# Graph neighbour layer followed by a top-two mixture of experts

A Trainium2 kernel in raw Bass, and a series of changes to it. Each change is traced through the code, then its result is given.

The kernel first runs 18 pipelined graph steps over 16 row tiles: TensorE aggregates neighbour features from the normalised input held as F16 pairs `XH` and `XL`, and VectorE, ScalarE and GpSimd form the residual `x1`, the normalised rows in `hrow` and the gates. In the same steps the expert weights pass through `w_stage` and are split into F16 high and low parts, one weight block per row tile. Then 39 slot tiles run: GpSimd gathers rows into `xg`, TensorE turns them and multiplies by an expert's first and second weights, ScalarE applies the ReLU, VectorE splits the hidden values and forms `y32` and `yg`, and GpSimd scatter-adds `yg` into `out`. Many buffers have two halves chosen by `u`, and counting semaphores awaited by tile number order their reuse.

## The inputs

The reference program's inputs, by name, type and shape:

~~~text
x: float32 [2048, 256]
adj: int32 [2048, 2048]
L0_gnn_W_self: float32 [256, 256]
L0_gnn_b_self: float32 [256]
L0_gnn_W_nb: float32 [256, 256]
L0_gnn_b_nb: float32 [256]
L0_gnn_W_comb: float32 [512, 256]
L0_gnn_b_comb: float32 [256]
L0_ffn_gate_w: float32 [256, 8]
L0_ffn_gate_b: float32 [8]
L0_ffn_w1: float32 [8, 256, 1024]
L0_ffn_b1: float32 [8, 1024]
L0_ffn_w2: float32 [8, 1024, 256]
L0_ffn_b2: float32 [8, 256]
~~~

## The kernel

This version passes the check below. Parts that the changes do not touch are left out, as marked.

~~~python
from contextlib import ExitStack
import concourse.bass as bass
from concourse import mybir
F32 = mybir.dt.float32
F16 = mybir.dt.float16
BF16 = mybir.dt.bfloat16
I32 = mybir.dt.int32
U32 = mybir.dt.uint32
ALU = mybir.AluOpType
ACT = mybir.ActivationFunctionType
AX = mybir.AxisListType.X
RADD = bass.bass_isa.ReduceOp.add
AT = bass.IndirectOffsetOnAxis
P = 128
EPS = 1e-5
TOP_EXP = 15
def wait(eng, sem, value):
    if isinstance(value, int) and value <= 0:
        return
    eng.wait_ge(sem, value)
def gnn_moe_kernel(nc, x, adj, w_self, b_self, w_nb, b_nb, w_comb, b_comb,
                   gate_w, gate_b, w1, b1, w2, b2, out):
    N, D = x.shape
    E, _, I = w1.shape
    KD = D // P
    KI = I // P
    NT = N // P
    HJ = NT // 2
    SLOT_TILES = (2 * N + E * (P - 1)) // P
    BLOCKS = N // P
    ROW = D + 2
    assert NT == 2 * E and BLOCKS * E == P and KD == 2
    hrows = nc.dram_tensor("hrows", [N, ROW], F32, kind="Internal").ap()
    idtab = nc.dram_tensor("idtab", [P, P], I32, kind="Internal").ap()
    idtab_flat = idtab.rearrange("b (s a) -> (b s) a", a=1)
    with ExitStack() as ctx:
        def sb(name, shape, dt):
            return ctx.enter_context(nc.sbuf_tensor(name, shape, dt))
        def psum(name, shape, dt):
            return ctx.enter_context(nc.psum_tensor(name, shape, dt))
        def sem(name):
            return ctx.enter_context(nc.semaphore(name))
        W1H = sb("W1H", [P, E, KD, I], F16)
        W1L = sb("W1L", [P, E, KD, I], F16)
        W2S = sb("W2S", [P, E, KI, 2 * D], F16)
        XH = sb("XH", [P, NT, D + 2], F16)
        XL = sb("XL", [P, NT, D], F16)
        adj_rows = sb("adj_rows", [P, 2, N], BF16)
        w_stage = sb("w_stage", [P, 2, KD * I], F32)
        maskT = sb("maskT", [P, 2, NT, P], F16)
        scr1 = W1L[:, E // 2:E].rearrange("p e k i -> p (e k i)").bitcast(F32)
        scr2 = W2S[:, 3 * E // 4:E].rearrange("p e k i -> p (e k i)").bitcast(F32)
        x0 = scr2.rearrange("p (t d) -> p t d", d=D)
        raw_self = scr1[:, 0:512].rearrange("p (k d) -> p k d", k=KD)
        raw_nb = scr1[:, 512:1024].rearrange("p (k d) -> p k d", k=KD)
        raw_comb = scr1[:, 1024:2048].rearrange("p (k d) -> p k d", k=2 * KD)
        selfT = scr1[:, 2048:2560].rearrange("p (k d) -> p k d", k=KD)
        nbT = scr1[:, 2560:3072].rearrange("p (k d) -> p k d", k=KD)
        bias_cols = scr1[:, 3072:3584].rearrange("p (k m) -> p k m", k=2 * KD)
        NB = E * KI + 2 * KD
# ... lines 61 to 86 left out
        aggn = sb("aggn", [P, D], F32)
        cT = sb("cT", [P, 4, P], F32)
        pre = sb("pre", [P, D], F32)
        x1 = sb("x1", [P, 2, D], F32)
        h32 = sb("h32", [P, D], F32)
        hT = sb("hT", [P, KD, P], F32)
        hrow = sb("hrow", [P, 2, ROW], F32)
        deg = sb("deg", [P, 2], F32)
        rdeg = sb("rdeg", [P, 2], F32)
        st2 = sb("st2", [P, 6], F32)
        mv2 = sb("mv2", [P, 2, 2], F32)
        ve2 = sb("ve2", [P, 2], F32)
        rs2 = sb("rs2", [P, 2], F32)
# ... lines 100 to 160 left out
        tile_expert = sb("tile_expert", [1, SLOT_TILES], I32)
        ws_flat = w_stage[:].rearrange("p u n -> p (u n)")
        act32 = ws_flat[:, 0:KI * P].rearrange("p (c s) -> p c s", c=KI)
        hid_h = ws_flat[:, 1024:2048].bitcast(F16).rearrange("p (b c s) -> p b c s", b=2, c=KI)
        hid_l = ws_flat[:, 2048:3072].bitcast(F16).rearrange("p (b c s) -> p b c s", b=2, c=KI)
        b2_all = adj_rows[:].rearrange("p u n -> p (u n)").bitcast(F32).rearrange("p (e d) -> p e d", e=E)
        XL_flat = XL[:].rearrange("p t d -> p (t d)")
        mt_flat = maskT[:].rearrange("p u j s -> p (u j s)")
        xg = mt_flat[:, 0:4 * ROW].bitcast(F32).rearrange("p (b d) -> p b d", b=2)
        xgT = mt_flat[:, 2080:3104].rearrange("p (b j s) -> p b j s", b=2, j=4)
        yg = XL_flat[:, 0:1024].bitcast(F32).rearrange("p (b d) -> p b d", b=2)
        y32 = XL_flat[:, 1024:1536].bitcast(F32)
        gate = sb("gate", [P, SLOT_TILES], F32)
        bank = [psum(f"bank{i}", [P, 512], F32) for i in range(8)]
        mask_ps = [bank[i][:].bitcast(BF16).rearrange("p (j s) -> p j s", s=P) for i in range(2)]
        agg_ps = [bank[2], bank[3]]
        trx_ps = bank[4][:].rearrange("p (k s) -> p k s", s=P)
        pre_ps = bank[5][:, 0:D]
# ... lines 179 to 263 left out
        s_gt = sem("s_gt")
        s_mm1 = [sem("s_mm1A"), sem("s_mm1B")]
        s_act = [sem("s_actA"), sem("s_actB")]
        s_hidh = [sem("s_hidhA"), sem("s_hidhB")]
        s_hidl = [sem("s_hidlA"), sem("s_hidlB")]
        s_mm2 = sem("s_mm2")
        s_ylo = sem("s_ylo")
        s_y32 = sem("s_y32")
        s_yg = sem("s_yg")
        s_add = sem("s_add")
        x_t = x.rearrange("(t p) d -> t p d", p=P)
        out_t = out.rearrange("(t p) d -> t p d", p=P)
        adj_t = adj.rearrange("(t p) j -> t p j", p=P)
        hrows_t = hrows.rearrange("(t p) d -> t p d", p=P)
        w1_t = w1.rearrange("e (k p) i -> e p k i", p=P)
        w2_t = w2.rearrange("e (c p) d -> e p c d", p=P)
        def stage_w(u):
            return w_stage[:, u].rearrange("p (k i) -> p k i", k=KD if u == 0 else KI)
        def wsplit(u, e):
            if u == 0:
                hi, lo = W1H[:, e], W1L[:, e]
            else:
                hi, lo = W2S[:, e, :, 0:D], W2S[:, e, :, D:2 * D]
            return hi.rearrange("p a k i -> p (a k) i"), lo.rearrange("p a k i -> p (a k) i")
        LAST = NT + 1
        def graph_steps(eng, step):
            for s in range(4):
                step(s, s % 2, s // 2)
            with eng.Fori(0, NT // 2 - 3) as q:
                for u in range(2):
                    step(q * 2 + (4 + u), u, q + 2)
            for s in range(NT - 2, NT + 2):
                step(s, s % 2, s // 2)
        def is_step(s, lo, hi):
            return not isinstance(s, int) or lo <= s <= hi
        def slot_steps(eng, step):
            step(0, 0, 0)
            step(1, 1, 0)
            with eng.Fori(0, SLOT_TILES // 2 - 1) as q:
                for u in range(2):
                    step(q * 2 + (2 + u), u, q + 1)
            step(SLOT_TILES - 1, 0, SLOT_TILES // 2)
# ... lines 306 to 308 left out
        def _(sp):
# ... lines 310 to 313 left out
            sp.dma_start(raw_comb, w_comb.rearrange("(k p) d -> p k d", p=P)).then_inc(s_wcomb, 16)
            sp.dma_start(b_rows[E * KI:E * KI + KD, :], b_self.rearrange("(k p) -> k p", p=P)).then_inc(s_small, 16)
            sp.dma_start(b_rows[E * KI + KD:NB, :], b_nb.rearrange("(k p) -> k p", p=P)).then_inc(s_small, 16)
            sp.dma_start(bias[:], b_comb.partition_broadcast(P)).then_inc(s_small, 16)
            sp.dma_start(gw[:], gate_w.rearrange("(k p) e -> p k e", p=P)).then_inc(s_small, 16)
            sp.dma_start(gb[:], gate_b.partition_broadcast(P)).then_inc(s_small, 16)
            sp.dma_start(b_rows[0:E * KI, :], b1.rearrange("e (c p) -> (e c) p", p=P)).then_inc(s_small, 16)
            def load_w(i, u, k):
                src = w1_t if u == 0 else w2_t
                e = k
                sp.dma_start(stage_w(u), src[bass.ds(e, 1)].rearrange("a p k i -> p (a k) i")).then_inc(s_w[u], 16)
            load_w(0, 0, 0)
            load_w(1, 1, 0)
            def step(s, u, k):
                if is_step(s, 0, NT - 1):
                    wait(sp, s_h, s - 1)
                    wait(sp, s_x1st[u], 16 * k)
                    sp.dma_start(x1[:, u], x_t[bass.ds(s, 1)].rearrange("t p d -> p (t d)")).then_inc(s_x[u], 16)
                if is_step(s, 1, NT - 2):
                    wait(sp, s_wlo, s)
                    load_w(s + 1, 1 - u, k + u)
                if is_step(s, 1, NT):
                    wait(sp, s_x1, s)
                    sp.dma_start(out_t[bass.ds(s - 1, 1)].rearrange("t p d -> p (t d)"), x1[:, 1 - u]).then_inc(s_x1st[1 - u], 16)
                if is_step(s, 2, LAST):
                    wait(sp, s_hlo, s - 1)
                    wait(sp, s_meta, s - 1)
                    sp.dma_start(hrows_t[bass.ds(s - 2, 1)].rearrange("t p d -> p (t d)"), hrow[:, u]).then_inc(s_hst[u], 16)
# ... lines 342 to 345 left out
        def _(pool):
# ... lines 347 to 352 left out
            def load_adj(s, u):
                pool.dma_start(adj_rows[:, u], adj_t[bass.ds(s, 1)].rearrange("t p j -> p (t j)")).then_inc(s_adj[u], 16)
            load_adj(0, 0)
            load_adj(1, 1)
# ... lines 357 to 364 left out
            pool.memset(minus_half[:], -0.5).then_inc(s_const, 1)
            pool.iota(iota_e[:], pattern=[[1, E]], base=0, channel_multiplier=0, allow_small_or_imprecise_dtypes=True).then_inc(s_const, 1)
            pool.iota(expert_base[:], pattern=[[N, E]], base=0, channel_multiplier=0, allow_small_or_imprecise_dtypes=True).then_inc(s_const, 1)
            pool.iota(expert_blk[:], pattern=[[BLOCKS, E]], base=0, channel_multiplier=0, allow_small_or_imprecise_dtypes=True).then_inc(s_const, 1)
            pool.iota(iota_p[:], pattern=[[0, 1]], base=0, channel_multiplier=1, allow_small_or_imprecise_dtypes=True).then_inc(s_const, 1)
            pool.iota(iota_f[:], pattern=[[1, P]], base=0, channel_multiplier=0, allow_small_or_imprecise_dtypes=True).then_inc(s_const, 1)
            pool.iota(slot_ids[:].rearrange("p (t c) -> p t c", c=2), pattern=[[2 * P, NT], [1, 2]], base=0, channel_multiplier=2).then_inc(s_const, 1)
            pool.wait_ge(s_const, 14)
# ... lines 373 to 379 left out
            def step(s, u, k):
                if is_step(s, 2, LAST):
                    wait(pool, s_hst[u], 16 * (k - 1))
                    pool.nop(nofuse=True)
                    wait(pool, s_h, s - 1)
                    pool.nop(nofuse=True)
                    halves = hrow[:, u, 0:D].bitcast(F16)
                    pool.tensor_copy(halves[:, 0:D], h32[:]).then_inc(s_hhi, 1)
                    wait(pool, s_hhi, s - 1)
                    pool.nop(nofuse=True)
                    pool.tensor_tensor(halves[:, D:2 * D], h32[:], halves[:, 0:D], ALU.subtract).then_inc(s_hlo, 1)
                if is_step(s, 0, NT - 1):
                    wait(pool, s_ct, s)
                    pool.nop(nofuse=True)
                    src_h = XH[:, bass.ds(s, 1), 0:D].rearrange("p a d -> p (a d)")
                    src_l = XL[:, bass.ds(s, 1), :].rearrange("p a d -> p (a d)")
                    pool.tensor_tensor(x32[:], src_h, src_l, ALU.add).then_inc(s_x32, 1)
                if is_step(s, 0, NT - 3):
                    wait(pool, s_tr[1], s + 1)
                    pool.nop(nofuse=True)
                    load_adj(s + 2, u)
                if is_step(s, 0, NT - 1):
                    wait(pool, s_sq, s + 1)
                    pool.nop(nofuse=True)
                    pool.partition_all_reduce(fro_now[:, u:u + 1], ssq[:, u:u + 1], P, RADD).then_inc(s_fro, 1)
                if is_step(s, 1, NT):
                    wait(pool, s_ve, s)
                    pool.nop(nofuse=True)
                    pool.tensor_tensor(rs2[:, 1 - u:2 - u], ve2[:, 1 - u:2 - u], minus_half[:, 0:1], ALU.pow).then_inc(s_rs, 1)
                if is_step(s, 2, LAST):
                    wait(pool, s_dest, s - 1)
                    pool.nop(nofuse=True)
                    pool.tensor_copy(ids_now[:, u], slot_ids[:, bass.ds((s - 2) * 2, 2)]).then_inc(s_idn, 1)
                    wait(pool, s_idn, s - 1)
                    pool.nop(nofuse=True)
                    for c in range(2):
                        pool.indirect_dma_start(out=idtab_flat, out_offset=AT(ap=dest_i[:, u, c:c + 1], axis=0),
                                                in_=ids_now[:, u, c:c + 1], in_offset=None).then_inc(s_idst[u], 16)
# ... lines 418 to 421 left out
            pool.indirect_dma_start(out=ids[0:SLOT_TILES, :], out_offset=None, in_=idtab,
                                    in_offset=AT(ap=blk_i[0:SLOT_TILES, 0:1], axis=0)).then_inc(s_ids, 16)
            for u in range(2):
                pool.wait_ge(s_hst[u], 16 * (NT // 2))
                pool.wait_ge(s_x1st[u], 16 * (NT // 2))
            pool.wait_ge(s_table, 1)
            def gather(t, u):
                pool.tensor_copy(src_now[:, u:u + 1], tile_src[:, bass.ds(t, 1)]).then_inc(s_src, 1)
                wait(pool, s_src, t + 1)
                pool.nop(nofuse=True)
                pool.indirect_dma_start(out=xg[:, u], out_offset=None, in_=hrows,
                                        in_offset=AT(ap=src_now[:, u:u + 1], axis=0)).then_inc(s_xg[u], 16)
            gather(0, 0)
            gather(1, 1)
            def scatter(t, u):
                pool.tensor_copy(dst_now[:, u:u + 1], tile_dst[:, bass.ds(t, 1)]).then_inc(s_dst, 1)
                wait(pool, s_dst, t + 1)
                pool.nop(nofuse=True)
                wait(pool, s_yg, t + 1)
                pool.nop(nofuse=True)
                wait(pool, s_add, 16 * t)
                pool.nop(nofuse=True)
                pool.indirect_dma_start(out=out, out_offset=AT(ap=dst_now[:, u:u + 1], axis=0),
                                        in_=yg[:, u], in_offset=None, bounds_check=N - 1, oob_is_err=False,
                                        compute_op=ALU.add).then_inc(s_add, 16)
            def step(t, u, k):
                if is_step(t, 0, SLOT_TILES - 3):
                    wait(pool, s_wsel, t + 1)
                    pool.nop(nofuse=True)
                    wait(pool, s_xgT, t + 1)
                    pool.nop(nofuse=True)
                    gather(t + 2, u)
                if is_step(t, 1, SLOT_TILES):
                    scatter(t - 1, 1 - u)
            step(0, 0, 0)
            step(1, 1, 0)
            with pool.Fori(0, SLOT_TILES // 2 - 2) as q:
                for u in range(2):
                    step(q * 2 + (2 + u), u, q + 1)
            for t in range(SLOT_TILES - 3, SLOT_TILES + 1):
                step(t, t % 2, t // 2)
            pool.wait_ge(s_add, 16 * SLOT_TILES)
        @block.scalar
        def _(act):
            act.wait_ge(s_const, 6)
            for i, (src, dst) in enumerate(((bank[2], selfT), (bank[3], nbT))):
                act.wait_ge(s_setT, i + 1)
                act.activation(dst, src[:].rearrange("p (k d) -> p k d", k=KD), ACT.Copy).then_inc(s_setTc, 1)
            for i, (src, dst) in enumerate(((bank[4], ws_prod), (bank[5], wn_prod))):
                act.wait_ge(s_setP, i + 1)
                act.activation(dst[:], src[:].rearrange("p (k d) -> p k d", k=KD), ACT.Copy).then_inc(s_setPc, 1)
            for g in range(4):
                act.wait_ge(s_xn, g + 1)
                act.activation(XH[:, 4 * g:4 * g + 4, 0:D], x0[:, 4 * g:4 * g + 4], ACT.Copy).then_inc(s_xh, 1)
            def step(s, u, k):
                if is_step(s, 1, NT):
                    wait(act, s_rdeg, s)
                    wait(act, s_ct, s - 1)
                    act.activation(aggn[:], agg_ps[1 - u][:, 0:D], ACT.Copy, scale=rdeg[:, 1 - u:2 - u]).then_inc(s_aggn, 1)
                    wait(act, s_ct, s)
                    wait(act, s_pre, s - 1)
                    act.activation(cT[:], trx_ps, ACT.Copy).then_inc(s_ctc, 1)
                if is_step(s, 2, LAST):
                    wait(act, s_ht, s - 1)
                    wait(act, s_lg, s - 2)
                    act.activation(hT[:], hT_ps, ACT.Copy).then_inc(s_htc, 1)
                if is_step(s, 0, NT - 1):
                    hi, _ = wsplit(u, bass.ds(k, 1))
                    wait(act, s_w[u], 16 * (k + 1))
                    wait(act, s_fro, s - 1)
                    act.activation(hi, stage_w(u), ACT.Square, accum_out=ssq[:, u:u + 1]).then_inc(s_sq, 1)
                if is_step(s, 2, LAST):
                    wait(act, s_shift, s - 1)
                    act.activation(pexp[:], lshift[:], ACT.Exp, accum_out=psum_e[:]).then_inc(s_pexp, 1)
                    wait(act, s_vdiff, s - 1)
                    act.activation(ediff[:], vdiff[:], ACT.Exp).then_inc(s_ediff, 1)
                if is_step(s, 0, NT - 1):
                    wait(act, s_scale, s + 1)
                    act.activation(hi, stage_w(u), ACT.Copy,
                                   scale=w_scale[:, bass.ds(s, 1)].bitcast(F32)).then_inc(s_whi, 1)
            graph_steps(act, step)
            act.wait_ge(s_param, 1)
            act.wait_ge(s_wlo, NT)
            act.wait_ge(s_table, 1)
            def step(t, u, k):
                e = act.value_load(tile_expert[0:1, bass.ds(t, 1)], min_val=0, max_val=E - 1)
                for half in range(2):
                    wait(act, s_mm1[half], t + 1)
                    wait(act, s_hidl[half], t)
                    for c in range(4 * half, 4 * half + 4):
                        src = bank[1 + 2 * u + half][:, (c % 4) * P:(c % 4 + 1) * P]
                        ins = act.activation(act32[:, c], src, ACT.Relu, scale=scaleA[:, bass.ds(e, 1)],
                                             bias=biasA[:, bass.ds(e, 1), c:c + 1].rearrange("p a c -> p (a c)"))
                    ins.then_inc(s_act[half], 1)
            slot_steps(act, step)
        @block.vector
        def _(dve):
# ... lines 519 to 528 left out
            dve.wait_ge(s_set, n)
            dve.tensor_scalar(ln_ve[:], ln_mv[:, :, 1], EPS, None, ALU.add).then_inc(s_set, 1)
            n += 1
            dve.wait_ge(s_b1T, 1)
# ... lines 533 to 535 left out
            for i in range(2 * KD):
                dve.tensor_scalar(bias_cols[:, i], ones_b[:], bT[:, E * KI + i:E * KI + i + 1], None, ALU.mult).then_inc(s_bcols, 1)
            dve.wait_ge(s_rstd, 1)
            for g in range(4):
# ... lines 540 to 549 left out
            dve.wait_ge(s_setP, 3)
            dve.tensor_tensor(bias[:], bank[6][:, 0:D], bias[:], ALU.add).then_inc(s_bias, 1)
            dve.tensor_tensor(b1sq, bT[:, 0:E * KI], bT[:, 0:E * KI], ALU.mult).then_inc(s_set, 1)
            n += 1
            dve.wait_ge(s_set, n)
            dve.tensor_reduce(b1q[:], b1sq.rearrange("p (e c) -> p e c", e=E), AX, ALU.add).then_inc(s_b1q, 1)
            dve.wait_ge(s_bias, 1)
            GATE = 15
            LN = 2
            def step(s, u, k):
# ... lines 560 to 565 left out
                if is_step(s, 2, LAST):
                    wait(dve, s_rs, s - 1)
                    wait(dve, s_ht, s - 2)
                    wait(dve, s_hlo, s - 2)
                    dve.tensor_scalar(h32[:], x1[:, u], mv2[:, u, 0:1], rs2[:, u:u + 1], ALU.subtract, ALU.mult).then_inc(s_h, 1)
                if is_step(s, 0, NT - 1):
                    for half in range(2):
                        wait(dve, s_tr[half], s + 1)
                        wait(dve, s_agg, s - 1)
                        dve.tensor_scalar(maskT[:, u, HJ * half:HJ * (half + 1)], mask_ps[half], 0.0, None,
                                          ALU.is_gt).then_inc(s_mask[half], 1)
                    col = bass.ds(s, 1)
                    wait(dve, s_fro, s + 1)
                    dve.tensor_copy(fro[:, col], fro_now[:, u:u + 1]).then_inc(s_frc, 1)
                    dve.tensor_scalar(half_exp[:, col], fro_now[:, u:u + 1].bitcast(I32), 24, None, ALU.logical_shift_right).then_inc(s_scl, 1)
                    wait(dve, s_scl, s + 1)
                    dve.tensor_scalar(w_scale[:, col], half_exp[:, col], -float(2 ** 23), float((189 + TOP_EXP) * 2 ** 23),
                                      ALU.mult, ALU.add).then_inc(s_scale, 1)
                if is_step(s, 1, NT):
                    hi, lo = wsplit(o, bass.ds(k if u else k - 1, 1))
                    wait(dve, s_whi, s)
                    dve.scalar_tensor_tensor(out=lo, in0=stage_w(o),
                                             scalar=w_scale[:, bass.ds(s - 1, 1)].bitcast(F32),
                                             in1=hi,
                                             op0=ALU.mult, op1=ALU.subtract).then_inc(s_wlo, 1)
                if is_step(s, 2, LAST):
                    r = s - 2
                    base, i = r * GATE, 0
                    wait(dve, s_lg, r + 1)
                    dve.tensor_tensor(lg[:], lg_ps, gb[:], ALU.add).then_inc(s_gate, 1)
                    wait(dve, s_gate, base + 1)
                    dve.tensor_reduce(lmax[:], lg[:], AX, ALU.max).then_inc(s_gate, 1)
                    wait(dve, s_gate, base + 2)
                    dve.tensor_scalar(lshift[:], lg[:], lmax[:], None, ALU.subtract).then_inc(s_shift, 1)
                    wait(dve, s_pexp, r + 1)
                    dve.reciprocal(prec[:], psum_e[:]).then_inc(s_gate, 1)
                    wait(dve, s_gate, base + 3)
                    dve.tensor_scalar(prob[:], pexp[:], prec[:], None, ALU.mult).then_inc(s_gate, 1)
                    wait(dve, s_gate, base + 4)
                    dve.nop(nofuse=True)
                    dve.max(top[:], prob[:]).then_inc(s_gate, 1)
                    wait(dve, s_gate, base + 5)
                    dve.tensor_tensor(vdiff[:], top[:, 1:2], top[:, 0:1], ALU.subtract).then_inc(s_vdiff, 1)
                    dve.max_index(top_i[:], top[:], prob[:]).then_inc(s_gate, 1)
                    wait(dve, s_gate, base + 6)
# ... lines 611 to 615 left out
                    wait(dve, s_rank, r)
                    dve.tensor_tensor(chosen[:], pick[:, 0], pick[:, 1], ALU.add).then_inc(s_chosen, 1)
                    wait(dve, s_ediff, r + 1)
                    dve.tensor_scalar(eplus[:], ediff[:], 1.0, None, ALU.add).then_inc(s_gate, 1)
                    wait(dve, s_gate, base + 10)
                    dve.reciprocal(gate0[:], eplus[:]).then_inc(s_gate, 1)
                    wait(dve, s_gate, base + 11)
                    wait(dve, s_hst[u], 16 * (k - 1))
                    meta = hrow[:, u, D:ROW]
                    dve.tensor_copy(meta[:, 0:1], gate0[:]).then_inc(s_gate, 1)
                    dve.scalar_tensor_tensor(out=meta[:, 1:2], in0=ediff[:], scalar=-1.0, in1=gate0[:],
                                             op0=ALU.add, op1=ALU.mult).then_inc(s_meta, 1)
                if is_step(s, 1, NT):
                    c, base = s - 1, (s - 1) * LN
                    wait(dve, s_pre, c + 1)
                    dve.tensor_tensor(pre[:], pre_ps, bias[:], ALU.add).then_inc(s_prec, 1)
                    wait(dve, s_prec, c + 1)
                    wait(dve, s_x[o], 16 * (k + u))
                    dve.scalar_tensor_tensor(out=x1[:, o], in0=pre[:], scalar=0.0, in1=x1[:, o],
                                             op0=ALU.max, op1=ALU.add).then_inc(s_x1, 1)
                    wait(dve, s_x1, c + 1)
                    dve.bn_stats(st2[:], x1[:, o]).then_inc(s_ln, 1)
# ... lines 638 to 640 left out
                    wait(dve, s_ln, base + 2)
                    dve.tensor_scalar(ve2[:, o:o + 1], mv2[:, o, 1:2], EPS, None, ALU.add).then_inc(s_ve, 1)
                if is_step(s, 2, LAST):
                    r, base = s - 2, (s - 2) * GATE
                    wait(dve, s_rank, r + 1)
                    dve.tensor_tensor(place[:], rank_ps, expert_base[:], ALU.add).then_inc(s_gate, 1)
                    dve.tensor_tensor(chosen_sum[:], chosen_sum[:], chosen[:], ALU.add).then_inc(s_gate, 1)
                    wait(dve, s_gate, base + 13)
                    for c in range(2):
# ... lines 650 to 657 left out
            def link(ins):
                nonlocal n
                ins.then_inc(s_tab, 1)
                n += 1
                dve.wait_ge(s_tab, n)
# ... lines 663 to 682 left out
            def plink(ins):
                nonlocal m
                ins.then_inc(s_prm, 1)
                m += 1
                dve.wait_ge(s_prm, m)
# ... lines 688 to 699 left out
            hs = h_scale[:].bitcast(F32)
            dve.tensor_tensor(biasA[:], b1T, hs.unsqueeze(2).to_broadcast([P, E, KI]), ALU.mult).then_inc(s_param, 1)
            dve.wait_ge(s_ids, 16)
            R = SLOT_TILES
# ... lines 704 to 707 left out
            link(dve.tensor_scalar(beyond[0:R, :], iota_f[0:R, :], tcol[0:R, 1:2], 2.0 * N, ALU.is_ge, ALU.mult))
            dve.tensor_tensor(tok_f[0:R, 1], tok_f[0:R, 0], beyond[0:R, :], ALU.add).then_inc(s_tokf, 1)
            dve.wait_ge(s_tabT, 1)
            link(dve.tensor_copy(tile_src[:], bank[4][:, 0:R]))
# ... lines 712 to 714 left out
            dve.wait_ge(s_table, 1)
            dve.wait_ge(s_b2, 16)
            def rows_turned(t, u):
                wait(dve, s_xgT, t + 1)
                wait(dve, s_mm1[1], t - 1)
                dve.tensor_copy(xgT[:, u], bank[0][:, 0:2 * P].bitcast(F16).rearrange("p (j s) -> p j s", s=P)).then_inc(s_xgc, 1)
                meta = xg[:, u, D:ROW]
                dve.scalar_tensor_tensor(out=gate[:, bass.ds(t, 1)], in0=meta[:, 1:2], scalar=tile_choice[:, bass.ds(t, 1)],
                                         in1=meta[:, 0:1], op0=ALU.mult, op1=ALU.add).then_inc(s_wsel, 1)
            def rows_out(t, u):
                e = dve.value_load(tile_expert[0:1, bass.ds(t, 1)], min_val=0, max_val=E - 1)
                wait(dve, s_mm2, t + 1)
                wait(dve, s_yg, t)
                dve.scalar_tensor_tensor(out=y32, in0=bank[5 + u][:, D:2 * D], scalar=scaleY[:, bass.ds(e, 1)],
                                         in1=b2_all[:, bass.ds(e, 1)].rearrange("p a d -> p (a d)"),
                                         op0=ALU.mult, op1=ALU.add).then_inc(s_ylo, 1)
                wait(dve, s_ylo, t + 1)
                dve.scalar_tensor_tensor(out=y32, in0=bank[5 + u][:, 0:D], scalar=scaleY[:, bass.ds(e, 1)],
                                         in1=y32, op0=ALU.mult, op1=ALU.add).then_inc(s_y32, 1)
                wait(dve, s_y32, t + 1)
                wait(dve, s_wsel, t + 1)
                if not isinstance(t, int) or t >= 2:
                    wait(dve, s_add, (t - 1) * 16)
                dve.tensor_scalar(yg[:, u], y32, gate[:, bass.ds(t, 1)], None, ALU.mult).then_inc(s_yg, 1)
            rows_turned(0, 0)
            def step(t, u, k):
                for half in range(2):
                    part = slice(4 * half, 4 * half + 4)
                    wait(dve, s_act[half], t + 1)
                    wait(dve, s_mm2, t - 1)
                    dve.tensor_copy(hid_h[:, u, part], act32[:, part]).then_inc(s_hidh[half], 1)
                    wait(dve, s_hidh[half], t + 1)
                    dve.tensor_tensor(hid_l[:, u, part], act32[:, part], hid_h[:, u, part], ALU.subtract).then_inc(s_hidl[half], 1)
                if not isinstance(t, int) or t < SLOT_TILES - 1:
                    rows_turned(t + 1, 1 - u)
                if not isinstance(t, int) or t >= 1:
                    rows_out(t - 1, 1 - u)
            slot_steps(dve, step)
            rows_out(SLOT_TILES - 1, 0)
        @block.tensor
        def _(pe):
# ... lines 756 to 779 left out
            pe.wait_ge(s_b1q, 1)
            def aggregate(s, u, half):
                for j in range(HJ * half, HJ * (half + 1)):
                    if isinstance(s, int) and s == 0 and j % 4 == 0:
                        pe.wait_ge(s_xl, j // 4 + 1)
                    pe.matmul(agg_ps[u][:, 0:D + 1], maskT[:, u, j], XH[:, j, 0:D + 1], start=(j == 0), stop=False)
                    ins = pe.matmul(agg_ps[u][:, 0:D], maskT[:, u, j], XL[:, j], start=False, stop=(j == NT - 1))
                return ins
            def step(s, u, k):
                if is_step(s, 0, NT - 1):
                    wait(pe, s_adj[u], 16 * (k + 1))
                    for half in range(2):
                        wait(pe, s_mask[half], s)
                        for j in range(HJ):
                            at = (half * HJ + j) * P
                            ins = pe.transpose(mask_ps[half][:, j], adj_rows[:, u, at:at + P], ident_b[:])
                        ins.then_inc(s_tr[half], 1)
                if is_step(s, 1, NT):
                    wait(pe, s_aggn, s)
                    wait(pe, s_x32, s)
                    wait(pe, s_ctc, s - 1)
                    for i, src in enumerate((aggn, x32)):
                        for kd in range(KD):
                            ins = pe.transpose(trx_ps[:, i * KD + kd], src[:, kd * P:(kd + 1) * P], ident_f[:])
                    ins.then_inc(s_ct, 1)
                if is_step(s, 2, LAST):
                    wait(pe, s_h, s - 1)
                    wait(pe, s_htc, s - 2)
                    for kd in range(KD):
                        ins = pe.transpose(hT_ps[:, kd], h32[:, kd * P:(kd + 1) * P], ident_f[:])
                    ins.then_inc(s_ht, 1)
                if is_step(s, 0, NT - 1):
                    wait(pe, s_mask[0], s + 1)
                    wait(pe, s_aggn, s - 1)
                    aggregate(s, u, 0)
                if is_step(s, 2, LAST):
                    wait(pe, s_htc, s - 1)
                    wait(pe, s_dest, s - 2)
                    for kd in range(KD):
                        ins = pe.matmul(lg_ps, hT[:, kd], gw[:, kd], start=(kd == 0), stop=(kd == KD - 1))
                    ins.then_inc(s_lg, 1)
                if is_step(s, 1, NT):
                    wait(pe, s_ctc, s)
                    wait(pe, s_prec, s - 1)
                    for i in range(2 * KD):
                        prod = wn_prod if i < KD else ws_prod
                        ins = pe.matmul(pre_ps, cT[:, i], prod[:, i % KD], start=(i == 0), stop=(i == 2 * KD - 1))
                    ins.then_inc(s_pre, 1)
                if is_step(s, 2, LAST):
                    wait(pe, s_chosen, s - 1)
                    pe.matmul(rank_ps, before[:], chosen[:], start=True, stop=False)
                    pe.matmul(rank_ps, ones_b[:], chosen_sum[:], start=False, stop=True).then_inc(s_rank, 1)
                if is_step(s, 0, NT - 1):
                    wait(pe, s_mask[1], s + 1)
                    aggregate(s, u, 1).then_inc(s_agg, 1)
            graph_steps(pe, step)
            pe.wait_ge(s_dest, NT)
            pe.matmul(cnt_ps, ones_b[:], chosen_sum[:], start=True, stop=True).then_inc(s_cnt, 1)
            pe.wait_ge(s_tokf, 1)
            R = SLOT_TILES
            for i in range(3):
                pe.transpose(bank[4][:, 64 * i:64 * i + R], tok_f[0:R, i], ident_f[0:R, 0:R])
            pe.transpose(bank[4][0:1, 192:192 + R], tcol[0:R, 2:3], ident_f[0:R, 0:R]).then_inc(s_tabT, 1)
            def turn_rows(t, u, k):
                wait(pe, s_xg[u], 16 * (k + 1))
                wait(pe, s_xgc, t)
                for j in range(4):
                    ins = pe.transpose(bank[0][:, 64 * j:64 * (j + 1)].bitcast(F16), xg[:, u, j * 64:(j + 1) * 64].bitcast(F16), ident_h[:])
                ins.then_inc(s_xgT, 1)
            def up(t, u):
                e = pe.value_load(tile_expert[0:1, bass.ds(t, 1)], min_val=0, max_val=E - 1)
                wait(pe, s_xgc, t + 1)
                for half in range(2):
                    wait(pe, s_act[half], t - 1)
                    for c in range(4 * half, 4 * half + 4):
                        dst = bank[1 + 2 * u + half][:, (c % 4) * P:(c % 4 + 1) * P]
                        for kd in range(KD):
                            cols = slice(c * P, (c + 1) * P)
                            hi = W1H[:, bass.ds(e, 1), kd, cols].rearrange("p a i -> p (a i)")
                            lo = W1L[:, bass.ds(e, 1), kd, cols].rearrange("p a i -> p (a i)")
                            pe.matmul(dst, hi, xgT[:, u, kd], start=(kd == 0), stop=False)
                            pe.matmul(dst, hi, xgT[:, u, KD + kd], start=False, stop=False)
                            ins = pe.matmul(dst, lo, xgT[:, u, kd], start=False, stop=(kd == KD - 1))
                    ins.then_inc(s_mm1[half], 1)
            def down(t, u):
                e = pe.value_load(tile_expert[0:1, bass.ds(t, 1)], min_val=0, max_val=E - 1)
                wait(pe, s_y32, t - 1)
                for c in range(KI):
                    if c % 4 == 0:
                        wait(pe, s_hidl[c // 4], t + 1)
                    both = W2S[:, bass.ds(e, 1), c].rearrange("p a d -> p (a d)")
                    hi = W2S[:, bass.ds(e, 1), c, 0:D].rearrange("p a d -> p (a d)")
                    pe.matmul(bank[5 + u][:], hid_h[:, u, c], both, start=(c == 0), stop=False)
                    ins = pe.matmul(bank[5 + u][:, 0:D], hid_l[:, u, c], hi, start=False, stop=(c == KI - 1))
                ins.then_inc(s_mm2, 1)
            pe.wait_ge(s_wlo, NT)
            pe.wait_ge(s_table, 1)
            turn_rows(0, 0, 0)
            def step(t, u, k):
                up(t, u)
                if not isinstance(t, int) or t < SLOT_TILES - 1:
                    turn_rows(t + 1, 1 - u, k + u)
                if not isinstance(t, int) or t >= 1:
                    down(t - 1, 1 - u)
            slot_steps(pe, step)
            down(SLOT_TILES - 1, 0)
_INS = ['x', 'adj', 'L0_gnn_W_self', 'L0_gnn_b_self', 'L0_gnn_W_nb', 'L0_gnn_b_nb', 'L0_gnn_W_comb', 'L0_gnn_b_comb',
        'L0_ffn_gate_w', 'L0_ffn_gate_b', 'L0_ffn_w1', 'L0_ffn_b1', 'L0_ffn_w2', 'L0_ffn_b2']
_OUTS = [((2048, 256), 'float32')]
def kernel(**inputs):
# ... lines 890 to 895 left out
    for name in _INS:
        a = _np.ascontiguousarray(inputs[name])
        arrays[f"in_{name}_dram"] = a
        args.append(nc.dram_tensor(f"in_{name}_dram", a.shape, _mybir.dt.from_np(a.dtype), kind="ExternalInput").ap())
    for i, (shape, dtype) in enumerate(_OUTS):
        dt = _mybir.dt.from_np(_np.dtype(dtype))
        args.append(nc.dram_tensor(f"out_{i}_dram", shape, dt, kind="ExternalOutput").ap())
# ... lines 903 to 907 left out
~~~

## The check

Each version is built for the chip and then run in the instruction-level simulator with its race detector on. The run must end, and the outputs must be finite and agree with the reference within bounds. A version can fail by a data race (a PSUM bank conflict among them), a semaphore race, a deadlock, NaN or inf, wrong values, a read of memory that it has not written, or a refusal by the build. The simulator fills memory that was never written with NaN and refuses most reads of bytes that still belong to an earlier tile.

## Change 1, to the kernel above

This one passes the check and is taken as given; a later change starts from it.

~~~diff
--- before.py
+++ after.py
@@ -725,12 +725,9 @@
                 e = dve.value_load(tile_expert[0:1, bass.ds(t, 1)], min_val=0, max_val=E - 1)
                 wait(dve, s_mm2, t + 1)
                 wait(dve, s_yg, t)
-                dve.scalar_tensor_tensor(out=y32, in0=bank[5 + u][:, D:2 * D], scalar=scaleY[:, bass.ds(e, 1)],
+                dve.scalar_tensor_tensor(out=y32, in0=bank[5 + u][:, 0:D], scalar=scaleY[:, bass.ds(e, 1)],
                                          in1=b2_all[:, bass.ds(e, 1)].rearrange("p a d -> p (a d)"),
-                                         op0=ALU.mult, op1=ALU.add).then_inc(s_ylo, 1)
-                wait(dve, s_ylo, t + 1)
-                dve.scalar_tensor_tensor(out=y32, in0=bank[5 + u][:, 0:D], scalar=scaleY[:, bass.ds(e, 1)],
-                                         in1=y32, op0=ALU.mult, op1=ALU.add).then_inc(s_y32, 1)
+                                         op0=ALU.mult, op1=ALU.add).then_inc(s_y32, 1)
                 wait(dve, s_y32, t + 1)
                 wait(dve, s_wsel, t + 1)
                 if not isinstance(t, int) or t >= 2:
~~~

## Change 2, on top of change 1

~~~diff
--- before.py
+++ after.py
@@ -42,14 +42,15 @@
             return ctx.enter_context(nc.semaphore(name))
         W1H = sb("W1H", [P, E, KD, I], F16)
         W1L = sb("W1L", [P, E, KD, I], F16)
-        W2S = sb("W2S", [P, E, KI, 2 * D], F16)
+        W2H = sb("W2H", [P, E, KI, D], F16)
+        W2L = sb("W2L", [P, E, KI, D], F16)
         XH = sb("XH", [P, NT, D + 2], F16)
         XL = sb("XL", [P, NT, D], F16)
         adj_rows = sb("adj_rows", [P, 2, N], BF16)
         w_stage = sb("w_stage", [P, 2, KD * I], F32)
         maskT = sb("maskT", [P, 2, NT, P], F16)
         scr1 = W1L[:, E // 2:E].rearrange("p e k i -> p (e k i)").bitcast(F32)
-        scr2 = W2S[:, 3 * E // 4:E].rearrange("p e k i -> p (e k i)").bitcast(F32)
+        scr2 = W2L[:, E // 2:E].rearrange("p e k i -> p (e k i)").bitcast(F32)
         x0 = scr2.rearrange("p (t d) -> p t d", d=D)
         raw_self = scr1[:, 0:512].rearrange("p (k d) -> p k d", k=KD)
         raw_nb = scr1[:, 512:1024].rearrange("p (k d) -> p k d", k=KD)
@@ -267,7 +268,6 @@
         s_hidh = [sem("s_hidhA"), sem("s_hidhB")]
         s_hidl = [sem("s_hidlA"), sem("s_hidlB")]
         s_mm2 = sem("s_mm2")
-        s_ylo = sem("s_ylo")
         s_y32 = sem("s_y32")
         s_yg = sem("s_yg")
         s_add = sem("s_add")
@@ -280,11 +280,8 @@
         def stage_w(u):
             return w_stage[:, u].rearrange("p (k i) -> p k i", k=KD if u == 0 else KI)
         def wsplit(u, e):
-            if u == 0:
-                hi, lo = W1H[:, e], W1L[:, e]
-            else:
-                hi, lo = W2S[:, e, :, 0:D], W2S[:, e, :, D:2 * D]
-            return hi.rearrange("p a k i -> p (a k) i"), lo.rearrange("p a k i -> p (a k) i")
+            hi, lo = (W1H, W1L) if u == 0 else (W2H, W2L)
+            return hi[:, e], lo[:, e]
         LAST = NT + 1
         def graph_steps(eng, step):
             for s in range(4):
@@ -433,7 +430,13 @@
                                         in_offset=AT(ap=src_now[:, u:u + 1], axis=0)).then_inc(s_xg[u], 16)
             gather(0, 0)
             gather(1, 1)
-            def scatter(t, u):
+            def step(t, u, k):
+                if is_step(t, 0, SLOT_TILES - 3):
+                    wait(pool, s_wsel, t + 1)
+                    pool.nop(nofuse=True)
+                    wait(pool, s_xgT, t + 1)
+                    pool.nop(nofuse=True)
+                    gather(t + 2, u)
                 pool.tensor_copy(dst_now[:, u:u + 1], tile_dst[:, bass.ds(t, 1)]).then_inc(s_dst, 1)
                 wait(pool, s_dst, t + 1)
                 pool.nop(nofuse=True)
@@ -444,21 +447,12 @@
                 pool.indirect_dma_start(out=out, out_offset=AT(ap=dst_now[:, u:u + 1], axis=0),
                                         in_=yg[:, u], in_offset=None, bounds_check=N - 1, oob_is_err=False,
                                         compute_op=ALU.add).then_inc(s_add, 16)
-            def step(t, u, k):
-                if is_step(t, 0, SLOT_TILES - 3):
-                    wait(pool, s_wsel, t + 1)
-                    pool.nop(nofuse=True)
-                    wait(pool, s_xgT, t + 1)
-                    pool.nop(nofuse=True)
-                    gather(t + 2, u)
-                if is_step(t, 1, SLOT_TILES):
-                    scatter(t - 1, 1 - u)
             step(0, 0, 0)
             step(1, 1, 0)
             with pool.Fori(0, SLOT_TILES // 2 - 2) as q:
                 for u in range(2):
                     step(q * 2 + (2 + u), u, q + 1)
-            for t in range(SLOT_TILES - 3, SLOT_TILES + 1):
+            for t in range(SLOT_TILES - 3, SLOT_TILES):
                 step(t, t % 2, t // 2)
             pool.wait_ge(s_add, 16 * SLOT_TILES)
         @block.scalar
@@ -487,9 +481,10 @@
                     act.activation(hT[:], hT_ps, ACT.Copy).then_inc(s_htc, 1)
                 if is_step(s, 0, NT - 1):
                     hi, _ = wsplit(u, bass.ds(k, 1))
+                    hi = hi.rearrange("p a k i -> p (a k i)")
                     wait(act, s_w[u], 16 * (k + 1))
                     wait(act, s_fro, s - 1)
-                    act.activation(hi, stage_w(u), ACT.Square, accum_out=ssq[:, u:u + 1]).then_inc(s_sq, 1)
+                    act.activation(hi, w_stage[:, u], ACT.Square, accum_out=ssq[:, u:u + 1]).then_inc(s_sq, 1)
                 if is_step(s, 2, LAST):
                     wait(act, s_shift, s - 1)
                     act.activation(pexp[:], lshift[:], ACT.Exp, accum_out=psum_e[:]).then_inc(s_pexp, 1)
@@ -861,13 +856,15 @@
             def down(t, u):
                 e = pe.value_load(tile_expert[0:1, bass.ds(t, 1)], min_val=0, max_val=E - 1)
                 wait(pe, s_y32, t - 1)
+                dst = bank[5 + u][:, 0:D]
                 for c in range(KI):
                     if c % 4 == 0:
                         wait(pe, s_hidl[c // 4], t + 1)
-                    both = W2S[:, bass.ds(e, 1), c].rearrange("p a d -> p (a d)")
-                    hi = W2S[:, bass.ds(e, 1), c, 0:D].rearrange("p a d -> p (a d)")
-                    pe.matmul(bank[5 + u][:], hid_h[:, u, c], both, start=(c == 0), stop=False)
-                    ins = pe.matmul(bank[5 + u][:, 0:D], hid_l[:, u, c], hi, start=False, stop=(c == KI - 1))
+                    hi = W2H[:, bass.ds(e, 1), c].rearrange("p a d -> p (a d)")
+                    lo = W2L[:, bass.ds(e, 1), c].rearrange("p a d -> p (a d)")
+                    pe.matmul(dst, hid_h[:, u, c], hi, start=(c == 0), stop=False)
+                    pe.matmul(dst, hid_h[:, u, c], lo, start=False, stop=False)
+                    ins = pe.matmul(dst, hid_l[:, u, c], hi, start=False, stop=(c == KI - 1))
                 ins.then_inc(s_mm2, 1)
             pe.wait_ge(s_wlo, NT)
             pe.wait_ge(s_table, 1)
~~~

The change splits `W2S` into `W2H` and `W2L`, sums three products in `down`, flattens the Square operands, and scatters tile `t` in Pool step `t`. Two things are to be checked: whether `x0`, now over `W2L[:, E // 2:E]`, is dead before those experts are written, and whether Pool's wait on `s_yg` for tile `t` needs nothing that Pool issues later.

`x0` needs 16 × 256 F32, 16 KiB per partition, and `W2L[:, E // 2:E]` is 4 × 8 × 256 F16, also 16 KiB. ScalarE's weight writes go to `W1H` and `W2H`, so these bytes are first overwritten by VectorE's `lo` of expert 4, weight index 9, in step 10. There VectorE has passed `wait(dve, s_agg, s - 1)` at 9. The first aggregate behind that count waited on `pe.wait_ge(s_xl, j // 4 + 1)` up to 4 and read all of `XH` and `XL`. The features have left `x0` by then.

Pool step `t` issues `gather(t + 2, u)` and then waits for `s_yg` at `t + 1`. That comes from `rows_out` of tile `t` in VectorE step `t + 1`, behind `rows_turned` of tile `t + 2`, which needs the gather just issued. `up` of tile `t + 1` and `down` of tile `t` need older gathers, so no circle forms.

In `down` all three products go to `dst` with `start=(c == 0)` on the first alone, so `rows_out` reads their full sum.

Verdict: it passes the check.

Result: the version passed the check.

## Change 3, on top of change 2

~~~diff
--- before.py
+++ after.py
@@ -481,10 +481,9 @@
                     act.activation(hT[:], hT_ps, ACT.Copy).then_inc(s_htc, 1)
                 if is_step(s, 0, NT - 1):
                     hi, _ = wsplit(u, bass.ds(k, 1))
-                    hi = hi.rearrange("p a k i -> p (a k i)")
                     wait(act, s_w[u], 16 * (k + 1))
                     wait(act, s_fro, s - 1)
-                    act.activation(hi, w_stage[:, u], ACT.Square, accum_out=ssq[:, u:u + 1]).then_inc(s_sq, 1)
+                    act.activation(hi, stage_w(u), ACT.Square, accum_out=ssq[:, u:u + 1]).then_inc(s_sq, 1)
                 if is_step(s, 2, LAST):
                     wait(act, s_shift, s - 1)
                     act.activation(pexp[:], lshift[:], ACT.Exp, accum_out=psum_e[:]).then_inc(s_pexp, 1)
@@ -492,7 +491,7 @@
                     act.activation(ediff[:], vdiff[:], ACT.Exp).then_inc(s_ediff, 1)
                 if is_step(s, 0, NT - 1):
                     wait(act, s_scale, s + 1)
-                    act.activation(hi, stage_w(u), ACT.Copy,
+                    act.activation(hi, w_stage[:, u], ACT.Copy,
                                    scale=w_scale[:, bass.ds(s, 1)].bitcast(F32)).then_inc(s_whi, 1)
             graph_steps(act, step)
             act.wait_ge(s_param, 1)
@@ -579,9 +578,9 @@
                 if is_step(s, 1, NT):
                     hi, lo = wsplit(o, bass.ds(k if u else k - 1, 1))
                     wait(dve, s_whi, s)
-                    dve.scalar_tensor_tensor(out=lo, in0=stage_w(o),
+                    dve.scalar_tensor_tensor(out=lo.rearrange("p a k i -> p (a k i)"), in0=w_stage[:, o],
                                              scalar=w_scale[:, bass.ds(s - 1, 1)].bitcast(F32),
-                                             in1=hi,
+                                             in1=hi.rearrange("p a k i -> p (a k i)"),
                                              op0=ALU.mult, op1=ALU.subtract).then_inc(s_wlo, 1)
                 if is_step(s, 2, LAST):
                     r = s - 2
~~~

The change passes unflattened `hi` to both ScalarE activations, with `stage_w(u)` for Square and `w_stage[:, u]` for Copy, and flattens VectorE's split operands. Two things are to be checked: whether each activation's differently shaped output and input are accepted and pair the same elements in order, and whether VectorE's flattened `lo` and `hi` pair with `w_stage[:, o]` element for element.

`w_stage[:, u]` is 2048 F32 values per partition, and `stage_w(u)` views them as 2 by 1024 or 8 by 256. `hi` is one expert of `W1H` or `W2H`, 1 by 2 by 1024 or 1 by 8 by 256, dense in the same order. The Trainium skill, page "SBUF — State Buffer", describes an operand as one start address with step and count pairs, so each operand carries its own pattern. The version it starts from already builds Copy with a flat `hi` against `stage_w(u)`, so equal shapes are not demanded. Input element `j` meets output element `j` in both activations, and `accum_out` sums the same 2048 squares.

On VectorE `lo` and `hi` have an expert axis of size one, so `"p a k i -> p (a k i)"` merges dense axes and yields index `k` times the row length plus `i`. This is the index of `w_stage[:, o]`. Copy left the rounded value in `hi` at that index, and the subtraction puts its remainder in `lo` there. The bytes touched and the waits on `s_w`, `s_scale` and `s_whi` are unchanged.

Verdict: it passes the check.

Result: the version passed the check.

## Change 4, on top of change 2

~~~diff
--- before.py
+++ after.py
@@ -28,9 +28,10 @@
     HJ = NT // 2
     SLOT_TILES = (2 * N + E * (P - 1)) // P
     BLOCKS = N // P
-    ROW = D + 2
+    META = 4
+    ROW = 2 * D + META
     assert NT == 2 * E and BLOCKS * E == P and KD == 2
-    hrows = nc.dram_tensor("hrows", [N, ROW], F32, kind="Internal").ap()
+    hrows = nc.dram_tensor("hrows", [N, ROW], F16, kind="Internal").ap()
     idtab = nc.dram_tensor("idtab", [P, P], I32, kind="Internal").ap()
     idtab_flat = idtab.rearrange("b (s a) -> (b s) a", a=1)
     with ExitStack() as ctx:
@@ -91,7 +92,7 @@
         x1 = sb("x1", [P, 2, D], F32)
         h32 = sb("h32", [P, D], F32)
         hT = sb("hT", [P, KD, P], F32)
-        hrow = sb("hrow", [P, 2, ROW], F32)
+        hrow = sb("hrow", [P, 2, ROW], F16)
         deg = sb("deg", [P, 2], F32)
         rdeg = sb("rdeg", [P, 2], F32)
         st2 = sb("st2", [P, 6], F32)
@@ -165,12 +166,11 @@
         hid_h = ws_flat[:, 1024:2048].bitcast(F16).rearrange("p (b c s) -> p b c s", b=2, c=KI)
         hid_l = ws_flat[:, 2048:3072].bitcast(F16).rearrange("p (b c s) -> p b c s", b=2, c=KI)
         b2_all = adj_rows[:].rearrange("p u n -> p (u n)").bitcast(F32).rearrange("p (e d) -> p e d", e=E)
-        XL_flat = XL[:].rearrange("p t d -> p (t d)")
         mt_flat = maskT[:].rearrange("p u j s -> p (u j s)")
-        xg = mt_flat[:, 0:4 * ROW].bitcast(F32).rearrange("p (b d) -> p b d", b=2)
-        xgT = mt_flat[:, 2080:3104].rearrange("p (b j s) -> p b j s", b=2, j=4)
-        yg = XL_flat[:, 0:1024].bitcast(F32).rearrange("p (b d) -> p b d", b=2)
-        y32 = XL_flat[:, 1024:1536].bitcast(F32)
+        xg = mt_flat[:, 0:2 * ROW].rearrange("p (b d) -> p b d", b=2)
+        xgT = mt_flat[:, 1040:2064].rearrange("p (b j s) -> p b j s", b=2, j=4)
+        yg = mt_flat[:, 2064:3088].bitcast(F32).rearrange("p (b d) -> p b d", b=2)
+        y32 = mt_flat[:, 3088:3600].bitcast(F32)
         gate = sb("gate", [P, SLOT_TILES], F32)
         bank = [psum(f"bank{i}", [P, 512], F32) for i in range(8)]
         mask_ps = [bank[i][:].bitcast(BF16).rearrange("p (j s) -> p j s", s=P) for i in range(2)]
@@ -380,11 +380,10 @@
                     pool.nop(nofuse=True)
                     wait(pool, s_h, s - 1)
                     pool.nop(nofuse=True)
-                    halves = hrow[:, u, 0:D].bitcast(F16)
-                    pool.tensor_copy(halves[:, 0:D], h32[:]).then_inc(s_hhi, 1)
+                    pool.tensor_copy(hrow[:, u, 0:D], h32[:]).then_inc(s_hhi, 1)
                     wait(pool, s_hhi, s - 1)
                     pool.nop(nofuse=True)
-                    pool.tensor_tensor(halves[:, D:2 * D], h32[:], halves[:, 0:D], ALU.subtract).then_inc(s_hlo, 1)
+                    pool.tensor_tensor(hrow[:, u, D:2 * D], h32[:], hrow[:, u, 0:D], ALU.subtract).then_inc(s_hlo, 1)
                 if is_step(s, 0, NT - 1):
                     wait(pool, s_ct, s)
                     pool.nop(nofuse=True)
@@ -492,7 +491,7 @@
                     act.activation(ediff[:], vdiff[:], ACT.Exp).then_inc(s_ediff, 1)
                 if is_step(s, 0, NT - 1):
                     wait(act, s_scale, s + 1)
-                    act.activation(hi, stage_w(u), ACT.Copy,
+                    act.activation(hi, w_stage[:, u], ACT.Copy,
                                    scale=w_scale[:, bass.ds(s, 1)].bitcast(F32)).then_inc(s_whi, 1)
             graph_steps(act, step)
             act.wait_ge(s_param, 1)
@@ -579,9 +578,9 @@
                 if is_step(s, 1, NT):
                     hi, lo = wsplit(o, bass.ds(k if u else k - 1, 1))
                     wait(dve, s_whi, s)
-                    dve.scalar_tensor_tensor(out=lo, in0=stage_w(o),
+                    dve.scalar_tensor_tensor(out=lo.rearrange("p a k i -> p (a k i)"), in0=w_stage[:, o],
                                              scalar=w_scale[:, bass.ds(s - 1, 1)].bitcast(F32),
-                                             in1=hi,
+                                             in1=hi.rearrange("p a k i -> p (a k i)"),
                                              op0=ALU.mult, op1=ALU.subtract).then_inc(s_wlo, 1)
                 if is_step(s, 2, LAST):
                     r = s - 2
@@ -616,7 +615,7 @@
                     dve.reciprocal(gate0[:], eplus[:]).then_inc(s_gate, 1)
                     wait(dve, s_gate, base + 11)
                     wait(dve, s_hst[u], 16 * (k - 1))
-                    meta = hrow[:, u, D:ROW]
+                    meta = hrow[:, u, 2 * D:ROW].bitcast(F32)
                     dve.tensor_copy(meta[:, 0:1], gate0[:]).then_inc(s_gate, 1)
                     dve.scalar_tensor_tensor(out=meta[:, 1:2], in0=ediff[:], scalar=-1.0, in1=gate0[:],
                                              op0=ALU.add, op1=ALU.mult).then_inc(s_meta, 1)
@@ -713,13 +712,12 @@
                 wait(dve, s_xgT, t + 1)
                 wait(dve, s_mm1[1], t - 1)
                 dve.tensor_copy(xgT[:, u], bank[0][:, 0:2 * P].bitcast(F16).rearrange("p (j s) -> p j s", s=P)).then_inc(s_xgc, 1)
-                meta = xg[:, u, D:ROW]
+                meta = xg[:, u, 2 * D:ROW].bitcast(F32)
                 dve.scalar_tensor_tensor(out=gate[:, bass.ds(t, 1)], in0=meta[:, 1:2], scalar=tile_choice[:, bass.ds(t, 1)],
                                          in1=meta[:, 0:1], op0=ALU.mult, op1=ALU.add).then_inc(s_wsel, 1)
             def rows_out(t, u):
                 e = dve.value_load(tile_expert[0:1, bass.ds(t, 1)], min_val=0, max_val=E - 1)
                 wait(dve, s_mm2, t + 1)
-                wait(dve, s_yg, t)
                 dve.scalar_tensor_tensor(out=y32, in0=bank[5 + u][:, 0:D], scalar=scaleY[:, bass.ds(e, 1)],
                                          in1=b2_all[:, bass.ds(e, 1)].rearrange("p a d -> p (a d)"),
                                          op0=ALU.mult, op1=ALU.add).then_inc(s_y32, 1)
@@ -836,7 +834,7 @@
                 wait(pe, s_xg[u], 16 * (k + 1))
                 wait(pe, s_xgc, t)
                 for j in range(4):
-                    ins = pe.transpose(bank[0][:, 64 * j:64 * (j + 1)].bitcast(F16), xg[:, u, j * 64:(j + 1) * 64].bitcast(F16), ident_h[:])
+                    ins = pe.transpose(bank[0][:, 64 * j:64 * (j + 1)].bitcast(F16), xg[:, u, j * P:(j + 1) * P], ident_h[:])
                 ins.then_inc(s_xgT, 1)
             def up(t, u):
                 e = pe.value_load(tile_expert[0:1, bass.ds(t, 1)], min_val=0, max_val=E - 1)
~~~

The change makes `hrows`, `hrow` and `xg` F16, moves `yg` and `y32` into `maskT`, flattens weight-split operands, and drops `rows_out`'s `s_yg` wait. Two things are to be checked: whether the previous tile's read of `y32` into `yg` is ordered before the next write of `y32`, and whether the new `mt_flat` ranges are disjoint, aligned and free of live mask data.

`rows_out` reads `y32` into `yg` and raises `s_yg`. `rows_out(SLOT_TILES - 1, 0)` follows the last step's `rows_out` and now waits only on `s_mm2` before it writes `y32`, which leaves that read unordered. This second fault lies behind the slot loop, long after the graph loop. The `mt_flat` ranges 0:1032, 1040:2064, 2064:3088 and 3088:3600 are disjoint, 4-byte aligned and inside 4096, and `s_mm2` stands behind every aggregate on TensorE.

The graph loop breaks first. VectorE stores two F32 words per row through `hrow[:, u, 2 * D:ROW].bitcast(F32)`, the last 4 of 516 F16 columns. SP's store then reads all of `hrow[:, u]` as F16. Each word's low half is 16 bits of an F32 mantissa, and one pattern in 32 has the F16 exponent all ones. With 128 × 2 low halves that is about eight per tile, NaN wherever the remaining bits are not zero, and the check rejects NaN.

The store itself would move the bits unchanged: the Trainium skill, page "DMA: Bandwidth & Descriptors", ties a cast to a source and a destination of different dtypes, and both sides are F16.

Verdict: it produces NaN or inf.

Result: the version produced NaN or inf.

~~~text
NonfiniteError: hrow has 7 nan elements, 0.010598352713178294%
~~~

## Change 5, to the kernel above

~~~diff
--- before.py
+++ after.py
@@ -745,8 +745,8 @@
                     dve.tensor_copy(hid_h[:, u, part], act32[:, part]).then_inc(s_hidh[half], 1)
                     wait(dve, s_hidh[half], t + 1)
                     dve.tensor_tensor(hid_l[:, u, part], act32[:, part], hid_h[:, u, part], ALU.subtract).then_inc(s_hidl[half], 1)
-                if not isinstance(t, int) or t < SLOT_TILES - 1:
-                    rows_turned(t + 1, 1 - u)
+                    if half == 0 and is_step(t, 0, SLOT_TILES - 2):
+                        rows_turned(t + 1, 1 - u)
                 if not isinstance(t, int) or t >= 1:
                     rows_out(t - 1, 1 - u)
             slot_steps(dve, step)
~~~

The change moves VectorE's `rows_turned(t + 1, 1 - u)` from after both halves of the hidden split to directly after half 0. Two things are to be checked: whether `s_xgT` and `s_mm1[1]` can reach the values `rows_turned` awaits before VectorE handles half 1 of tile `t`, and whether `xgT[:, 1 - u]` is no longer being read by `up` when it is overwritten.

`rows_turned(t + 1, 1 - u)` waits for `s_xgT` at `t + 2` and `s_mm1[1]` at `t`. TensorE raises the first in its step `t`, in `turn_rows` of tile `t + 1` after `up(t, u)`. That `up` needs `s_xgc` at `t + 1`, given in VectorE step `t - 1`, and `s_act[1]` at `t - 1`, which needs `s_hidl[1]` at `t - 2`. `turn_rows` also needs the gather of tile `t + 1`. Pool issues it in step `t - 1`, behind the scatter of tile `t - 3`, whose `rows_out` ran in VectorE step `t - 2`. `down(t - 2, u)`, which TensorE issues before `up(t, u)`, needs `s_hidl` at `t - 1` and `s_y32` at `t - 3`, both from earlier VectorE steps. Half 1 of tile `t` is in none of these chains.

`xgT[:, 1 - u]` was last read by `up` of tile `t - 1`, and `s_mm1[1]` reaches `t` on that call's last matmul. The Trainium skill, page "TensorE: Matmul & The Clock Gate", says matmuls complete in program order, so its reads in both halves are over.

The guard `is_step(t, 0, SLOT_TILES - 2)` admits 0 to 37 and every loop index, as `t < SLOT_TILES - 1` did. With `half == 0`, each tile is turned once.

Verdict: it passes the check.

Result: the version passed the check.

## Change 6, to the kernel above

~~~diff
--- before.py
+++ after.py
@@ -433,7 +433,13 @@
                                         in_offset=AT(ap=src_now[:, u:u + 1], axis=0)).then_inc(s_xg[u], 16)
             gather(0, 0)
             gather(1, 1)
-            def scatter(t, u):
+            def step(t, u, k):
+                if is_step(t, 0, SLOT_TILES - 3):
+                    wait(pool, s_wsel, t + 1)
+                    pool.nop(nofuse=True)
+                    wait(pool, s_xgT, t + 1)
+                    pool.nop(nofuse=True)
+                    gather(t + 2, u)
                 pool.tensor_copy(dst_now[:, u:u + 1], tile_dst[:, bass.ds(t, 1)]).then_inc(s_dst, 1)
                 wait(pool, s_dst, t + 1)
                 pool.nop(nofuse=True)
@@ -444,21 +450,12 @@
                 pool.indirect_dma_start(out=out, out_offset=AT(ap=dst_now[:, u:u + 1], axis=0),
                                         in_=yg[:, u], in_offset=None, bounds_check=N - 1, oob_is_err=False,
                                         compute_op=ALU.add).then_inc(s_add, 16)
-            def step(t, u, k):
-                if is_step(t, 0, SLOT_TILES - 3):
-                    wait(pool, s_wsel, t + 1)
-                    pool.nop(nofuse=True)
-                    wait(pool, s_xgT, t + 1)
-                    pool.nop(nofuse=True)
-                    gather(t + 2, u)
-                if is_step(t, 1, SLOT_TILES):
-                    scatter(t - 1, 1 - u)
             step(0, 0, 0)
             step(1, 1, 0)
             with pool.Fori(0, SLOT_TILES // 2 - 2) as q:
                 for u in range(2):
                     step(q * 2 + (2 + u), u, q + 1)
-            for t in range(SLOT_TILES - 3, SLOT_TILES + 1):
+            for t in range(SLOT_TILES - 3, SLOT_TILES):
                 step(t, t % 2, t // 2)
             pool.wait_ge(s_add, 16 * SLOT_TILES)
         @block.scalar
~~~

The change folds `scatter` into Pool's `step`, so that step `t` gathers tile `t + 2` and then scatters tile `t`, and ends the loop one step earlier. Two things are to be checked: whether the wait on `s_yg` for tile `t` depends only on gathers already issued, and whether every tile is scattered once with its own `u` and matching `s_dst` and `s_add` counts.

VectorE raises `s_yg` to `t + 1` in `rows_out` of tile `t`, in its step `t + 1`, behind `rows_turned` of tile `t + 2`. That needs `turn_rows` of tile `t + 2` in TensorE step `t + 1`, and so the gather of tile `t + 2`. `up` of tile `t + 1` and `down` of tile `t` need older gathers. Pool step `t` issues `gather(t + 2, u)` before its wait on `s_yg`, and that gather's own waits concern tile `t`. The gather of tile `t + 3` enters nowhere. For the last two tiles all gathers are out.

`step(0, 0, 0)`, `step(1, 1, 0)`, 17 trips of two for tiles 2 to 35, and `range(36, 39)` give 39 scatters, each with the parity of its tile, the half of `yg` that `rows_out` filled. Each adds 1 to `s_dst` and 16 to `s_add`, matching the waits at `t + 1`, `16 * t` and the final `16 * SLOT_TILES`. `dst_now[:, u]` is rewritten after scatter `t - 1` waited for `16 * (t - 1)`, when the DMA of tile `t - 2` had landed.

Verdict: it passes the check.

Result: the version passed the check.
